# A change to a kernel

A Trainium2 kernel in raw Bass. Each change is traced through the code before it is run; then its result is given, and at the end why.

## The inputs

From the reference program:

~~~python
kernel_name = 'mk_decoder_preln_d1_seqx_r8_7d9250'
~~~

The reference program's inputs, by name, type and shape:

~~~text
x: float32 [8, 128, 128]
ctx_1024: float32 [8, 128, 128]
mask_BxS2_if1: int32 [8, 128]
L0_attn_w_qkv: float32 [128, 384]
L0_attn_w_proj: float32 [128, 128]
L0_attn_b_proj: float32 [128]
L0_xattn_Wq: float32 [128, 128]
L0_xattn_Wk: float32 [128, 128]
L0_xattn_Wv: float32 [128, 128]
L0_xattn_Wo: float32 [128, 128]
L0_ffn_w_gate: float32 [128, 8]
L0_ffn_w1: float32 [8, 128, 256]
L0_ffn_w3: float32 [8, 128, 256]
L0_ffn_w2: float32 [8, 256, 128]
~~~

## The kernel

This version passes the check below. Parts that the changes do not touch are left out, as marked.

~~~python
from contextlib import ExitStack
import concourse.bass as bass
from concourse import mybir
ALU = mybir.AluOpType
ACT = mybir.ActivationFunctionType
AX = mybir.AxisListType
F32 = mybir.dt.float32
BF16 = mybir.dt.bfloat16
I32 = mybir.dt.int32
U32 = mybir.dt.uint32
P = 128
NB = 8
NH = 16
DH = P // NH
GH = 4
NU = NH // GH
NA = 2 * NB
UNITS = NA * NU
LEAD_UNITS = 9
LEAD_PREP = 6
START = 4
FIRST = START - LEAD_PREP
LAG = 2
FIRST_WEIGHTS = 12
PR = 3
NE = 8
NHID = 256
NC = NHID // P
HB = NB // 2
SLOTS = 6
QK_ROWS = DH * SLOTS
ROWS = 96
ONES = 0x3F803F80
PAD_ROW = 48
SHIFT_ROW = 64
BIG = 1e30
EPS = 1e-5
SCALE = float(DH) ** -0.5
C_ID, C_CAUSAL, C_COS, C_SIN, C_IOTA, C_HALF = 0, P, 2 * P, 3 * P, 4 * P, 4 * P + NE
NCONST = 4 * P + 2 * NE
def decoder_block(nc, x, ctx_in, mask, w_qkv, w_proj, b_proj, wq, wk, wv, wo, w_gate, w1, w3, w2, const, out):
    with ExitStack() as stack:
        def sb(name, shape, dt):
            return stack.enter_context(nc.sbuf_tensor(name, shape, dt))
        def psum(name):
            return stack.enter_context(nc.psum_tensor(name, [P, 512], F32))
        def sem(name):
            return stack.enter_context(nc.semaphore(name))
        bank_a = [psum("bank_a0"), psum("bank_a1")]
        bank_b = [psum("bank_b0"), psum("bank_b1")]
        bank_r = [psum("bank_r0"), psum("bank_r1")]
        bank_m = psum("bank_m")
# ... lines 53 to 57 left out
        sin_t = consts[:, C_SIN:C_SIN + P]
        iota = consts[:, C_IOTA:C_IOTA + NE]
        minus_half = consts[:, C_HALF:C_HALF + NE]
        ident_h = sb("ident_h", [P, P], BF16)
        causal_h = sb("causal_h", [P, P], BF16)
# ... lines 63 to 70 left out
        wxT = sb("wxT", [P, 4, P], F32)
        gate_sb = sb("gate_sb", [P, NE], F32)
        w1_sb = sb("w1_sb", [P, NE, NHID], F32)
        w3_sb = sb("w3_sb", [P, NE, NHID], F32)
        w2_sb = sb("w2_sb", [P, NE, NC, P], F32)
        res = sb("res", [P, NB, P], F32)
        ctx_sb = sb("ctx_sb", [P, NB, P], F32)
# ... lines 78 to 100 left out
        neg_max_h = sb("neg_max_h", [P, 2, 2, NH], BF16)
        shift = sb("shift", [2 * NH, 2, P], BF16)
        nan_fix = sb("nan_fix", [P, 4, NH], F32)
        probs = sb("probs", [P, PR, GH * P], F32)
        r_sb = sb("r_sb", [P, GH * P], F32)
        rden = sb("rden", [P, NH], F32)
        attn_o = sb("attn_o", [P, P], F32)
        attn_oT = sb("attn_oT", [P, P], F32)
        logits = sb("logits", [P, NB, NE], F32)
        top = sb("top", [P, NB, 8], F32)
        top_i = sb("top_i", [P, NB, 8], U32)
        top_f = sb("top_f", [P, NB, 2], F32)
        gap = sb("gap", [P, NB], F32)
        e_gap = sb("e_gap", [P, NB], F32)
        gden = sb("gden", [P, NB], F32)
        prob1 = sb("prob1", [P, NB], F32)
        prob2 = sb("prob2", [P, NB], F32)
        pick1 = sb("pick1", [P, NB, NE], F32)
        pick2 = sb("pick2", [P, NB, NE], F32)
        gates = sb("gates", [P, NB, NE], F32)
        hid = q_room[:, 0:2, :].bitcast(F32).rearrange("p r (c t) -> p r c t", c=NC)
        silu_sb = q_room[:, 2, :].bitcast(F32).rearrange("p (c t) -> p c t", c=NC)
        scratch = nc.dram_tensor("scratch", (NA, 2, P, SLOTS, P), BF16, kind="Internal").ap()
        in_const, in_mask, in_wqkv, in_ctx = sem("in_const"), sem("in_mask"), sem("in_wqkv"), sem("in_ctx")
        in_wx, in_proj, in_gate, in_w13, in_w2 = sem("in_wx"), sem("in_proj"), sem("in_gate"), sem("in_w13"), sem("in_w2")
        in_x = [sem("in_x0"), sem("in_x1")]
        const_h = sem("const_h")
        q_zero = [sem(f"q_zero{b}") for b in range(NB)]
        k_zero, k_ones = sem("k_zero"), sem("k_ones")
        qx_zero, qx_ones = sem("qx_zero"), sem("qx_ones")
        v_zero, v_one = [sem("v_zero0"), sem("v_zero1")], sem("v_one")
        w_swapped, turn_ready, turned = sem("w_swapped"), sem("turn_ready"), sem("turned")
        stats_done, rstd_done, veps_done = sem("stats_done"), sem("rstd_done"), sem("veps_done")
        xn1_done, xn_done, bias_added = sem("xn1_done"), sem("xn_done"), sem("bias_added")
        x1T_ready, x1T_taken = sem("x1T_ready"), sem("x1T_taken")
        qkv_ready, rope_done, v_ready, v_taken = sem("qkv_ready"), sem("rope_done"), sem("v_ready"), sem("v_taken")
        sum_done, hi_done, rest_done, mid_done, lo_done, rep_done = (
            sem("sum_done"), sem("hi_done"), sem("rest_done"), sem("mid_done"), sem("lo_done"), sem("rep_done"))
        qkvx_ready, hix_done, vx_taken = sem("qkvx_ready"), sem("hix_done"), sem("vx_taken")
        restx_done, midx_done, lox_done, repx_done = sem("restx_done"), sem("midx_done"), sem("lox_done"), sem("repx_done")
        written = [sem(f"written{n}") for n in range(NA)]
        stacked = [sem(f"stacked{n}") for n in range(NA)]
        shifted = [sem(f"shifted{n}") for n in range(NA)]
        sa_ready, max_done = sem("sa_ready"), sem("max_done")
        nmh_done, nmT_ready, nmT_taken, nan_done = sem("nmh_done"), sem("nmT_ready"), sem("nmT_taken"), sem("nan_done")
        sb_ready, exp_done, masked, pv_done = sem("sb_ready"), sem("exp_done"), sem("masked"), sem("pv_done")
        r_taken, rT_ready, norm_done = sem("r_taken"), sem("rT_ready"), sem("norm_done")
        oT_ready, oT_taken, proj_ready, res_done = sem("oT_ready"), sem("oT_taken"), sem("proj_ready"), sem("res_done")
        xT_ready, xT_taken = sem("xT_ready"), sem("xT_taken")
        gate_ready, logits_taken, gap_done, e_gap_done, gates_done = (
            sem("gate_ready"), sem("logits_taken"), sem("gap_done"), sem("e_gap_done"), sem("gates_done"))
        top_done, pick_done = sem("top_done"), sem("pick_done")
        up_ready, silu_done, hid_done, down_ready, y_taken = (
            sem("up_ready"), sem("silu_done"), sem("hid_done"), sem("down_ready"), sem("y_taken"))
        out_done = sem("out_done")
        CHUNKS = 2 * NE
        items = []
        for k in range(CHUNKS + 1):
            if k < CHUNKS:
                items += [("up", k, c) for c in range(NC)]
            if k >= 1:
                items.append(("down", k - 1, 0))
        TAIL = NA + 2
        tail_steps = [(n, g) for n in range(NA, TAIL) for g in range(NU)]
        QX_CLEAR = 6
        GATE_STEP, GATE_ITEM = (NB + HB + 2, 1), 4
        def items_behind(n, g):
            if (n, g) not in tail_steps:
                return []
            at = tail_steps.index((n, g))
            return items[at:at + 1] if at < len(tail_steps) - 1 else items[at:]
        start_banks = [bank_b[0], bank_b[1], bank_r[0], bank_r[1]]
        block = stack.enter_context(nc.Block())
        @block.sync
        def _(sp):
            for half in range(2):
                sp.dma_start(res[:, half * HB:(half + 1) * HB, :],
                             x[half * HB:(half + 1) * HB].rearrange("b t c -> t b c")).then_inc(in_x[half], 16)
                if half == 0:
                    sp.dma_start(consts[:], const).then_inc(in_const, 16)
                    sp.dma_start(wqkv_sb[:], w_qkv).then_inc(in_wqkv, 16)
            sp.dma_start(mask_i[:], mask).then_inc(in_mask, 16)
            for i, w in enumerate((wq, wk, wv, wo)):
                sp.dma_start(wx_sb[:, i, :], w).then_inc(in_wx, 16)
            sp.dma_start(ctx_sb[:], ctx_in.rearrange("b t c -> t b c")).then_inc(in_ctx, 16)
            sp.dma_start(wproj_sb[:], w_proj).then_inc(in_proj, 16)
            sp.dma_start(bias_sb[:], b_proj.rearrange("(o c) -> o c", o=1).to_broadcast([P, P])).then_inc(in_proj, 16)
            sp.dma_start(gate_sb[:], w_gate).then_inc(in_gate, 16)
            def read_rows(n, q_to):
                sp.wait_ge(written[n], 16)
                for t, to in enumerate((q_to, k_rows)):
                    sp.dma_start(to[0:QK_ROWS, n % NB, :, :],
                                 scratch[n, t].rearrange("(h d) s t -> (d s) h t", d=DH)).then_inc(stacked[n], 16)
# ... lines 194 to 199 left out
            def write_parts(n):
                tile = parts[:, n % 2] if n < NB else parts_x[:, n % 2]
                sp.wait_ge(lo_done if n < NB else lox_done, n % NB + 1)
                sp.wait_ge(rep_done if n < NB else repx_done, n % NB + 1)
                sp.dma_start(scratch[n].rearrange("a p s t -> p a (s t)"),
                             tile[:, 0:2 * SLOTS, :].rearrange("p (a s) t -> p a (s t)", a=2)).then_inc(written[n], 16)
            def put_shift(n):
                sp.wait_ge(nmT_taken, n + 1)
                sp.wait_ge(sa_ready, NU * (n + 1))
                rows = q_rows if n < NB else qx_rows
                sp.dma_start(rows[SHIFT_ROW:SHIFT_ROW + 2, n % NB, :, :], shift[:, n % 2, :])\
                    .then_inc(shifted[n], 16)
            def stack_self(p):
                sp.wait_ge(q_zero[p], 1)
                read_rows(p, q_rows)
            for p in range(START - 1):
                stack_self(p)
            for n in range(FIRST, NA):
                if 0 <= n + 1 < NA:
                    put_shift(n + 1)
                if START - 1 <= n - 2 + LEAD_PREP < NB:
                    stack_self(n - 2 + LEAD_PREP)
                b = n - 4
                if 0 <= b < NB:
                    if b == 0:
                        sp.wait_ge(qx_zero, NB)
                        sp.dma_start(qx_rows[PAD_ROW:PAD_ROW + 1, :, :, :],
                                     one_rows[0:1].unsqueeze(1).to_broadcast([1, NB * NH // 4, 4 * P]))\
                            .then_inc(qx_ones, 16)
                    sp.wait_ge(sb_ready, NU * (b + 1))
                    read_rows(NB + b, qx_rows)
                e = 2 * (n - FIRST_WEIGHTS)
                if 0 <= e < NE:
                    sp.dma_start(w1_sb[:, e:e + 2, :], w1[e:e + 2].rearrange("e d h -> d e h")).then_inc(in_w13, 16)
                    sp.dma_start(w3_sb[:, e:e + 2, :], w3[e:e + 2].rearrange("e d h -> d e h")).then_inc(in_w13, 16)
                    sp.dma_start(w2_sb[:, e:e + 2], w2[e:e + 2].rearrange("e (c p) d -> p e c d", p=P)).then_inc(in_w2, 16)
                if n - 1 + LEAD_PREP < NB:
                    write_parts(n - 1 + LEAD_PREP)
                if 0 <= n - 3 < NB:
                    write_parts(NB + n - 3)
            for half in range(2):
                sp.wait_ge(y_taken, NE * (half + 1))
                sp.dma_start(out[half * HB:(half + 1) * HB].rearrange("b t c -> t b c"),
                             res[:, half * HB:(half + 1) * HB, :]).then_inc(out_done, 16)
            sp.wait_ge(out_done, 32)
        @block.tensor
        def _(pe):
            def transpose_x1(half, bank):
                for i in range(HB):
                    pe.wait_ge(xn1_done, half * HB + i + 1)
                    mm = pe.transpose(bank[:, i * P:(i + 1) * P], xn1[:, half * HB + i, :], ident)
                mm.then_inc(x1T_ready, 1)
            def project_qk(p, bank):
                for i, w in enumerate((wqkv_sb[:, 0:P], wqkv_sb[:, P:2 * P], wswap[:, 0:P], wswap[:, P:2 * P])):
                    mm = pe.matmul(bank[:, i * P:(i + 1) * P], w, x1T[:, p, :], start=True, stop=True)
                mm.then_inc(qkv_ready, 1)
            def project_v(half, bank):
                for i in range(HB):
                    mm = pe.matmul(bank[:, i * P:(i + 1) * P], x1T[:, half * HB + i, :], wqkv_sb[:, 2 * P:3 * P],
                                   start=True, stop=True)
                mm.then_inc(v_ready, 1)
            def turn(i):
                if i == 0:
                    pe.wait_ge(in_ctx, 16)
                    pe.wait_ge(v_taken, 2)
                else:
                    pe.wait_ge(turned, i)
                if i == 2:
                    pe.wait_ge(in_wx, 64)
                for j in range(4):
                    src = wx_sb[:, j, :] if i == 2 else ctx_sb[:, 4 * i + j, :]
                    mm = pe.transpose(bank_m[:, j * P:(j + 1) * P], src, ident)
                mm.then_inc(turn_ready, 1)
            def scores_a(u):
                n, g = divmod(u, NU)
                b = n % NB
                if g == 0:
                    pe.wait_ge(stacked[n], 32)
                if u == 0:
                    pe.wait_ge(k_ones, 32)
                if u == NB * NU:
                    pe.wait_ge(qx_ones, 16)
                q = q_rows if n < NB else qx_rows
                if u < 2:
                    pe.wait_ge(v_taken if u else x1T_taken, 1)
                else:
                    pe.wait_ge(max_done, u - 1)
                bank = bank_a[u % 2]
                for j in range(GH):
                    h = g * GH + j
                    mm = pe.matmul(bank[:, j * P:(j + 1) * P], q[:, b, h, :], k_rows[:, b, h, :],
                                   start=(n < NB or j == 0), stop=(n < NB), skip_group_check=True)
                if n >= NB:
                    mm = pe.matmul(bank[:, :], ident_h[:], causal_h[:].unsqueeze(1).to_broadcast([P, GH, P]),
                                   start=False, stop=True, skip_group_check=True)
                mm.then_inc(sa_ready, 1)
            def scores_b(u):
                n, g = divmod(u, NU)
                b = n % NB
                if g == 0:
                    pe.wait_ge(shifted[n], 16)
                if u >= 2:
                    pe.wait_ge(exp_done, u - 1)
                q = q_rows if n < NB else qx_rows
                for j in range(GH):
                    h = g * GH + j
                    mm = pe.matmul(bank_b[u % 2][:, j * P:(j + 1) * P], k_rows[:, b, h, :], q[:, b, h, :],
                                   start=True, stop=True)
                mm.then_inc(sb_ready, 1)
            def product_v(u):
                n, g = divmod(u, NU)
                if g == 0:
                    if n == 0:
                        pe.wait_ge(v_one, 2)
                    if n < NB:
                        pe.wait_ge(v_taken, n // HB + 1)
                    else:
                        pe.wait_ge(vx_taken, n - NB + 1)
                    if n >= 2:
                        pe.wait_ge(r_taken, n - 1)
                if n < NB:
                    pe.wait_ge(exp_done, u + 1)
                else:
                    pe.wait_ge(masked, u - NB * NU + 1)
                for j in range(GH):
                    mm = pe.matmul(bank_r[n % 2][32 * j:32 * j + 32, g * P:(g + 1) * P],
                                   v_aug[:, n % NB, g * GH + j, :], probs[:, u % PR, j * P:(j + 1) * P],
                                   start=True, stop=True)
                mm.then_inc(pv_done, 1)
            def max_transpose(n):
                pe.wait_ge(nmh_done, n + 1)
                if n == 0:
                    pe.wait_ge(const_h, 1)
                pe.transpose(bank_n[0:2 * NH, 0:P // 2].bitcast(BF16),
                             neg_max_h[:, n % 2, :, :].rearrange("p a h -> p (a h)"), ident_h[:]).then_inc(nmT_ready, 1)
            def up(k, c):
                half, e = divmod(k, NE)
                if k == 0 and c == 0:
                    pe.wait_ge(in_w13, 16 * NE)
                    pe.wait_ge(max_done, UNITS)
                    pe.wait_ge(exp_done, UNITS)
                if k >= 1:
                    pe.wait_ge(silu_done, NC * (k - 1) + c + 1)
                    pe.wait_ge(hid_done, NC * (k - 1) + c + 1)
                if e == 0 and c == 0:
                    pe.wait_ge(xT_taken, NB + HB * (half + 1))
                rhs = x3T[:, half * HB:(half + 1) * HB, :].rearrange("p b t -> p (b t)")
                pe.matmul(bank_a[c][:, :], w1_sb[:, e, c * P:(c + 1) * P], rhs, start=True, stop=True)
                pe.matmul(bank_b[c][:, :], w3_sb[:, e, c * P:(c + 1) * P], rhs, start=True, stop=True)\
                    .then_inc(up_ready, 1)
            def down(k):
                if k == 0:
                    pe.wait_ge(in_w2, 16 * NE // 2)
                    pe.wait_ge(r_taken, NA)
                if k >= 2:
                    pe.wait_ge(y_taken, k - 1)
                pe.wait_ge(hid_done, NC * (k + 1))
                for bb in range(HB):
                    for c in range(NC):
                        mm = pe.matmul(bank_r[k % 2][:, bb * P:(bb + 1) * P], hid[:, k % 2, c, bb * P:(bb + 1) * P],
                                       w2_sb[:, k % NE, c, :], start=(c == 0), stop=(c == NC - 1))
                mm.then_inc(down_ready, 1)
            pe.wait_ge(in_const, 16)
            transpose_x1(0, bank_a[0])
            pe.wait_ge(in_wqkv, 16)
            pe.wait_ge(w_swapped, 1)
            pe.wait_ge(x1T_taken, 1)
            for p in range(START):
                project_qk(p, start_banks[p])
            transpose_x1(1, bank_m)
            project_v(0, bank_a[1])
            pe.wait_ge(x1T_taken, 2)
            project_v(1, bank_m)
            for u in range(LEAD_UNITS + FIRST * NU):
                scores_a(u)
            for n in range(FIRST, TAIL):
                for g in range(NU):
                    u = n * NU + g
                    if 0 <= u + LEAD_UNITS < UNITS:
                        scores_a(u + LEAD_UNITS)
                    if 0 <= u < UNITS:
                        scores_b(u)
                    if 0 <= u - LAG < UNITS:
                        product_v(u - LAG)
                    if g == 0 and 2 <= n <= NA + 1:
                        pe.wait_ge(oT_taken, n - 1)
                        if n == 2:
                            pe.wait_ge(in_proj, 32)
                        pe.matmul(bank_m[:, 0:P], attn_oT[:], wproj_sb[:] if n - 2 < NB else wxT[:, 3, :],
                                  start=True, stop=True).then_inc(proj_ready, 1)
                    if g == 0:
                        if 0 <= n + 1 < NA:
                            if n - 1 + LEAD_PREP < NB:
                                pe.wait_ge(rope_done, n + LEAD_PREP)
# ... lines 394 to 398 left out
                            max_transpose(n + 1)
                    if n == -1 and g >= 1:
                        turn(g - 1)
                    if g == 2:
                        if n + LEAD_PREP < NB:
                            if n + 1 >= 0:
                                pe.wait_ge(nmT_taken, n + 2)
                            project_qk(n + LEAD_PREP, bank_n)
                        if 1 <= n <= NA:
                            if n == 1:
                                pe.wait_ge(turned, 3)
                            if n >= 2:
                                pe.wait_ge(res_done, n - 1)
                            pe.wait_ge(r_taken, n)
                            for i in range(GH):
                                mm = pe.transpose(bank_m[:, i * P:(i + 1) * P], r_sb[:, i * P:(i + 1) * P], ident)
                            mm.then_inc(rT_ready, 1)
                        if n >= 2:
                            if n + 1 < NA:
                                pe.wait_ge(nmT_taken, n + 2)
                            else:
                                pe.wait_ge(logits_taken, n - NB - 2)
                            pe.wait_ge(xn_done, n - 1)
                            pe.transpose(bank_n[:, P:2 * P], xn[:, n % 2, :], ident).then_inc(xT_ready, 1)
                    if g == 3:
                        if 1 <= n <= NA:
                            pe.wait_ge(norm_done, n)
                            pe.transpose(bank_m[:, 0:P], attn_o[:], ident).then_inc(oT_ready, 1)
                        if n + LEAD_PREP < NB:
                            if n >= 2:
                                pe.wait_ge(rope_done, n + LEAD_PREP + 1)
                        elif n + 1 < NA:
                            pe.wait_ge(nmT_taken, n + 2)
                        if 0 <= n - 2 < NB:
                            m = n - 2
                            pe.wait_ge(xT_taken, m + 1)
                            pe.matmul(bank_n[:, 0:P], wxT[:, 0, :], x2T[:, m % 2, :], start=True, stop=True)
                            pe.matmul(bank_n[:, P:2 * P], wxT[:, 1, :], ctxT[:, m, :], start=True, stop=True)
                            pe.matmul(bank_n[:, 2 * P:3 * P], ctxT[:, m, :], wxT[:, 2, :], start=True, stop=True)\
                                .then_inc(qkvx_ready, 1)
                        if n - 2 >= NB:
                            m = n - 2 - NB
                            if n == NB + 2:
                                pe.wait_ge(in_gate, 16)
                            if m >= 1:
                                pe.wait_ge(logits_taken, m)
                            pe.wait_ge(xT_taken, n - 1)
                            pe.matmul(bank_n[:, 0:NE], x3T[:, m, :], gate_sb[:], start=True, stop=True)\
                                .then_inc(gate_ready, 1)
                    for kind, k, c in items_behind(n, g):
                        if kind == "up":
                            up(k, c)
                        else:
                            down(k)
        @block.scalar
        def _(act):
            def clear(rows, b, done):
                act.memzero(rows[:, b].rearrange("p h t -> p (h t)")).then_inc(done, 1)
            def copy_x1T(half, bank):
                act.wait_ge(x1T_ready, half + 1)
                act.activation(x1T[:, half * HB:(half + 1) * HB, :], bank[:, :].rearrange("p (b t) -> p b t", b=HB), ACT.Copy)\
                    .then_inc(x1T_taken, 1)
            def copy_v(half, bank):
                act.wait_ge(v_ready, half + 1)
                act.wait_ge(v_zero[half], 1)
                act.activation(v_aug[:, half * HB:(half + 1) * HB, :, 0:DH],
                               bank[:, :].rearrange("p (b h d) -> p b h d", b=HB, d=DH), ACT.Copy).then_inc(v_taken, 1)
            def hi_self(p):
                act.wait_ge(sum_done, p + 1)
                if p >= 2:
                    act.wait_ge(written[p - 2], 16)
                act.activation(parts[:, p % 2, 0:9:8, :], qk_f[:, p % 2], ACT.Copy).then_inc(hi_done, 1)
            def mid_self(p):
                act.wait_ge(rest_done, p + 1)
                act.activation(parts[:, p % 2, 3:8:4, :], rest[:, p % 2], ACT.Copy).then_inc(mid_done, 1)
            def hi_cross(m):
                act.wait_ge(qkvx_ready, m + 1)
                act.wait_ge(pv_done, NU * (m + 1))
                act.activation(v_aug[:, m, :, 0:DH], bank_n[:, 2 * P:3 * P].rearrange("p (h d) -> p h d", h=NH), ACT.Copy)\
                    .then_inc(vx_taken, 1)
                if m >= 2:
                    act.wait_ge(written[NB + m - 2], 16)
                act.activation(parts_x[:, m % 2, 0:9:8, :], bank_n[:, 0:2 * P].rearrange("p (a t) -> p a t", a=2), ACT.Copy)\
                    .then_inc(hix_done, 1)
            def mid_cross(m):
                act.wait_ge(restx_done, m + 1)
                act.activation(parts_x[:, m % 2, 3:8:4, :], rest_x[:, m % 2], ACT.Copy).then_inc(midx_done, 1)
            def write_start(n):
                tile = parts[:, n % 2]
                act.wait_ge(lo_done, n + 1)
                act.wait_ge(rep_done, n + 1)
                act.dma_start(scratch[n].rearrange("a p s t -> p a (s t)"),
                             tile[:, 0:2 * SLOTS, :].rearrange("p (a s) t -> p a (s t)", a=2)).then_inc(written[n], 16)
            def take_max(n):
                act.wait_ge(nmT_ready, n + 1)
                if n >= 2:
                    act.wait_ge(shifted[n - 2], 16)
                act.activation(shift[:, n % 2, :], bank_n[0:2 * NH, 0:P // 2].bitcast(BF16), ACT.Copy).then_inc(nmT_taken, 1)
            def exp_gap(half):
                hs = slice(half * HB, (half + 1) * HB)
                act.wait_ge(gap_done, half + 1)
                act.activation(e_gap[:, hs], gap[:, hs], ACT.Exp).then_inc(e_gap_done, 1)
            def silu(k, c):
                act.wait_ge(up_ready, NC * k + c + 1)
                if k >= 1:
                    act.wait_ge(hid_done, NC * (k - 1) + c + 1)
                elif c == 0:
                    act.wait_ge(sb_ready, NB * NU)
                act.activation(silu_sb[:, c, :], bank_a[c][:, :], ACT.Silu).then_inc(silu_done, 1)
            for b in range(2, 5):
                clear(k_rows, b, k_zero)
            act.memzero(v_aug[:, 0:HB].rearrange("p b h c -> p (b h c)")).then_inc(v_zero[0], 1)
            for b in range(1, 3):
                clear(q_rows, b, q_zero[b])
            copy_x1T(0, bank_a[0])
            hi_self(0)
            mid_self(0)
            hi_self(1)
            write_start(0)
            mid_self(1)
            copy_x1T(1, bank_m)
            copy_v(0, bank_a[1])
            write_start(1)
            hi_self(2)
            copy_v(1, bank_m)
            mid_self(2)
            hi_self(3)
            write_start(2)
            for n in range(FIRST, TAIL):
                for g in range(NU):
                    u = n * NU + g
                    if 0 <= u < UNITS:
                        act.wait_ge(sb_ready, u + 1)
                        if u >= PR:
                            act.wait_ge(pv_done, u - PR + 1)
                        act.activation(probs[:, u % PR, :], bank_b[u % 2][:, :], ACT.Exp, scale=SCALE)\
                            .then_inc(exp_done, 1)
                    if n == -1 and g >= 1:
                        act.wait_ge(turn_ready, g)
                        act.activation(wxT[:] if g == 3 else ctxT[:, 4 * (g - 1):4 * g, :],
                                       bank_m[:, :].rearrange("p (a t) -> p a t", a=4), ACT.Copy).then_inc(turned, 1)
                    if g == 0 and 0 <= n + 1 < NA:
                        take_max(n + 1)
                    if g == 1:
                        if 1 <= n <= NA:
                            act.wait_ge(pv_done, NU * n)
                            if n >= 2:
                                act.wait_ge(rT_ready, n - 1)
                            act.activation(r_sb[:], bank_r[(n - 1) % 2][:, :], ACT.Copy).then_inc(r_taken, 1)
                        if 0 <= n - 1 + LEAD_PREP < NB:
                            mid_self(n - 1 + LEAD_PREP)
                        if 0 <= n - 3 < NB:
                            mid_cross(n - 3)
                    if g == 2:
                        if n >= 2:
                            m = n - 2
                            act.wait_ge(xT_ready, m + 1)
                            if 2 <= m < NB:
                                act.wait_ge(qkvx_ready, m - 1)
                            act.activation(x2T[:, m % 2, :] if m < NB else x3T[:, m - NB, :], bank_n[:, P:2 * P],
                                           ACT.Copy).then_inc(xT_taken, 1)
                    if g == 3:
                        if 1 <= n <= NA:
                            act.wait_ge(oT_ready, n)
                            if n >= 2:
# ... lines 564 to 571 left out
                    for kind, k, c in items_behind(n, g):
                        if (kind, k) == ("down", GATE_ITEM):
                            exp_gap(1)
                        if kind == "up":
                            silu(k, c)
        @block.vector
        def _(dve):
            steps = [0]
            dve_step = sem("dve_step")
            def then(ins):
                steps[0] += 1
                ins.then_inc(dve_step, 1)
                dve.wait_ge(dve_step, steps[0])
            def repeat(tile):
                by8 = tile.rearrange("p (a s) t -> p a s t", a=2)
                dve.tensor_copy(by8[:, :, 1:3, :], by8[:, :, 0:1, :].to_broadcast([P, 2, 2, P]))
                return dve.tensor_copy(tile[:, 5:12:6, :], tile[:, 3:8:4, :])
            def repeat_self(p):
                dve.wait_ge(mid_done, p + 1)
                repeat(parts[:, p % 2]).then_inc(rep_done, 1)
            def norm_stats(src, slot):
                then(dve.bn_stats(stats[:, slot, :], src))
                dve.bn_aggr(mv[:, slot, :], stats[:, slot, :]).then_inc(stats_done, 1)
            def normalise(dst, src, slot, done):
                dve.tensor_scalar(dst, src, mv[:, slot, 0:1], rstd[:, slot:slot + 1], ALU.subtract, ALU.mult)\
                    .then_inc(done, 1)
            def maximum(u):
                n, g = divmod(u, NU)
                dve.wait_ge(sa_ready, u + 1)
                if g == 0 and n >= 2:
                    dve.wait_ge(nmh_done, n - 1)
                    if n >= NB + 2:
                        dve.wait_ge(nan_done, n - 1 - NB)
                dve.tensor_reduce(neg_max[:, n % 2, g * GH:(g + 1) * GH],
                                  bank_a[u % 2][:, :].rearrange("p (h k) -> p h k", h=GH), AX.X, ALU.max, negate=True)\
                    .then_inc(max_done, 1)
            def split_max(n):
                dve.wait_ge(max_done, NU * (n + 1))
                if n >= 2:
                    dve.wait_ge(nmT_ready, n - 1)
                then(dve.tensor_copy(neg_max_h[:, n % 2, 0, :], neg_max[:, n % 2, :]))
                dve.tensor_tensor(neg_max_h[:, n % 2, 1, :], neg_max[:, n % 2, :], neg_max_h[:, n % 2, 0, :],
                                  ALU.subtract).then_inc(nmh_done, 1)
                if n >= NB:
                    if n >= NB + 4:
                        dve.wait_ge(norm_done, n - 3)
                    dve.tensor_scalar(nan_fix[:, n % 4, :], neg_max[:, n % 2, :], 1e10, 0.0, ALU.mult, ALU.mult)\
                        .then_inc(nan_done, 1)
            def rope(p, bank):
                dve.wait_ge(qkv_ready, p + 1)
                if p >= 2:
                    dve.wait_ge(sum_done, p - 1)
                v = bank[:, :].rearrange("p (a t) -> p a t", a=4)
                dve.tensor_tensor(rot[:, p % 2], v[:, 0:2, :], cos_t.unsqueeze(1).to_broadcast([P, 2, P]), ALU.mult)
                dve.tensor_tensor(rot_sw[:, p % 2], v[:, 2:4, :], sin_t.unsqueeze(1).to_broadcast([P, 2, P]), ALU.mult)\
                    .then_inc(rope_done, 1)
            def rest_self(p):
                dve.wait_ge(sum_done, p + 1)
                dve.wait_ge(hi_done, p + 1)
                if p >= 2:
                    dve.wait_ge(lo_done, p - 1)
                dve.tensor_tensor(rest[:, p % 2], qk_f[:, p % 2], parts[:, p % 2, 0:9:8, :],
                                   ALU.subtract).then_inc(rest_done, 1)
            def divide(n):
                dve.wait_ge(rT_ready, n + 1)
                v = bank_m[:, :].rearrange("p (h c) -> p h c", c=32)
                then(dve.reciprocal(rden[:], v[:, :, DH]))
                if n >= NB:
                    dve.wait_ge(nan_done, n - NB + 1)
                    then(dve.tensor_tensor(rden[:], rden[:], nan_fix[:, n % 4, :], ALU.add))
                if n >= 1:
                    dve.wait_ge(oT_ready, n)
                dve.tensor_tensor(attn_o[:].rearrange("p (h d) -> p h d", h=NH), v[:, :, 0:DH],
                                  rden[:].unsqueeze(2).to_broadcast([P, NH, DH]), ALU.mult).then_inc(norm_done, 1)
            def add_residual(n):
                b = n % NB
                dve.wait_ge(proj_ready, n + 1)
                if n % HB == 0 and n < NB:
                    dve.wait_ge(bias_added, n // HB + 1)
                if n >= NB:
                    dve.wait_ge(res_done, n - NB + 1)
                dve.tensor_tensor(res[:, b, :], bank_m[:, 0:P], res[:, b, :], ALU.add).then_inc(res_done, 1)
                dve.wait_ge(res_done, n + 1)
                norm_stats(res[:, b, :], NB + n)
            def two_largest(b):
                dve.wait_ge(logits_taken, b + 1)
                then(dve.max(out=top[:, b, :], in_=logits[:, b, :]))
                dve.max_index(out=top_i[:, b, :], in_max=top[:, b, :], in_values=logits[:, b, :]).then_inc(top_done, 1)
            def picks(half):
                hs = slice(half * HB, (half + 1) * HB)
                wide = [P, HB, NE]
                dve.wait_ge(top_done, HB * (half + 1))
                dve.tensor_tensor(gap[:, hs], top[:, hs, 1], top[:, hs, 0], ALU.subtract).then_inc(gap_done, 1)
                then(dve.tensor_copy(top_f[:, hs, :], top_i[:, hs, 0:2]))
                for i, pick in enumerate((pick1, pick2)):
                    dve.tensor_tensor(pick[:, hs, :], iota.unsqueeze(1).to_broadcast(wide),
                                      top_f[:, hs, i].unsqueeze(2).to_broadcast(wide), ALU.is_equal).then_inc(pick_done, 1)
            def gate_values(half):
                hs = slice(half * HB, (half + 1) * HB)
                wide = [P, HB, NE]
                dve.wait_ge(e_gap_done, half + 1)
                dve.wait_ge(pick_done, 2 * (half + 1))
                then(dve.tensor_scalar(gden[:, hs], e_gap[:, hs], 1.0, None, ALU.add))
                then(dve.reciprocal(prob1[:, hs], gden[:, hs]))
                dve.tensor_tensor(pick1[:, hs, :], pick1[:, hs, :], prob1[:, hs].unsqueeze(2).to_broadcast(wide), ALU.mult)
                then(dve.tensor_tensor(prob2[:, hs], e_gap[:, hs], prob1[:, hs], ALU.mult))
                then(dve.tensor_tensor(pick2[:, hs, :], pick2[:, hs, :], prob2[:, hs].unsqueeze(2).to_broadcast(wide), ALU.mult))
                dve.tensor_tensor(gates[:, hs, :], pick1[:, hs, :], pick2[:, hs, :], ALU.add).then_inc(gates_done, 1)
            def hidden(k, c):
                dve.wait_ge(silu_done, NC * k + c + 1)
                if k == 0 and c == 0:
                    dve.wait_ge(sb_ready, NB * NU)
                if k >= 2 and c == 0:
                    dve.wait_ge(down_ready, k - 1)
                dve.tensor_tensor(hid[:, k % 2, c, :], bank_b[c][:, :], silu_sb[:, c, :], ALU.mult).then_inc(hid_done, 1)
            def add_expert(k):
                half, e = divmod(k, NE)
                dve.wait_ge(down_ready, k + 1)
                if e == 0:
                    dve.wait_ge(gates_done, half + 1)
                    dve.wait_ge(res_done, NB + HB * (half + 1))
                if k >= 1:
                    dve.wait_ge(y_taken, k)
                for bb in range(HB):
                    b = half * HB + bb
                    ins = dve.scalar_tensor_tensor(out=res[:, b, :], in0=bank_r[k % 2][:, bb * P:(bb + 1) * P],
                                                   scalar=gates[:, b, e:e + 1], in1=res[:, b, :],
                                                   op0=ALU.mult, op1=ALU.add)
                ins.then_inc(y_taken, 1)
            dve.memset(one_rows[:].bitcast(U32), ONES)
            for b in range(2):
                dve.memset(k_rows[:, b].bitcast(U32), 0).then_inc(k_zero, 1)
            dve.memset(q_rows[:, 0].bitcast(U32), 0).then_inc(q_zero[0], 1)
            dve.wait_ge(in_x[0], 16)
            for b in range(HB):
                norm_stats(res[:, b, :], b)
            dve.wait_ge(in_const, 16)
            dve.wait_ge(in_wqkv, 16)
            src = wqkv_sb[:, 0:2 * P].rearrange("p (h s j) -> p h s j", s=2, j=DH // 2)
# ... lines 711 to 715 left out
            dve.wait_ge(in_mask, 16)
            dve.tensor_scalar(pad_rows[:], mask_i[:], 0.0, -BIG, ALU.is_equal, ALU.mult).then_inc(const_h, 1)
            dve.wait_ge(rstd_done, 1)
            for b in range(HB):
# ... lines 720 to 740 left out
            dve.memset(v_aug[:, HB:NB, :, DH], 1.0).then_inc(v_one, 1)
            for u in range(LEAD_UNITS + FIRST * NU):
                maximum(u)
            for n in range(FIRST, TAIL):
                for g in range(NU):
                    u = n * NU + g
                    if 0 <= u + LEAD_UNITS < UNITS:
                        maximum(u + LEAD_UNITS)
                    if g == 3 and 0 <= n + 2 < NA:
                        split_max(n + 2)
                    if g == 0 and 2 <= n <= NA + 1:
                        add_residual(n - 2)
                    if g == 1:
# ... lines 754 to 758 left out
                    if g == 2:
                        if 1 <= n <= NA:
                            divide(n - 1)
                        if 0 <= n - 1 + LEAD_PREP < NB:
# ... lines 763 to 768 left out
                    if g == 3:
# ... lines 770 to 776 left out
                        if n - 2 >= NB:
                            m = n - 2 - NB
                            dve.wait_ge(gate_ready, m + 1)
                            dve.tensor_copy(logits[:, m, :], bank_n[:, 0:NE]).then_inc(logits_taken, 1)
                            two_largest(m)
                            if m % HB == HB - 1:
# ... lines 783 to 785 left out
                    for kind, k, c in items_behind(n, g):
                        if (kind, k) == ("down", GATE_ITEM):
                            gate_values(1)
                        if kind == "up":
                            hidden(k, c)
                        else:
                            add_expert(k)
        @block.gpsimd
        def _(pool):
            def clear(rows, b, done):
                pool.memset(rows[:, b].bitcast(U32), 0).then_inc(done, 1)
            def inverse_std(slots, count):
                pool.wait_ge(stats_done, slots.stop)
                pool.tensor_scalar(veps[:, slots], mv[:, slots, 1], EPS, 1.0, ALU.add, ALU.mult).then_inc(veps_done, 1)
                pool.wait_ge(veps_done, count)
                pool.tensor_tensor(rstd[:, slots], veps[:, slots], minus_half[:, 0:slots.stop - slots.start], ALU.pow)\
                    .then_inc(rstd_done, 1)
            def sum_self(p):
                pool.wait_ge(rope_done, p + 1)
                if p >= 2:
                    pool.wait_ge(hi_done, p - 1)
                    pool.wait_ge(rest_done, p - 1)
                pool.tensor_tensor(qk_f[:, p % 2], rot[:, p % 2], rot_sw[:, p % 2], ALU.add).then_inc(sum_done, 1)
            def rest_self(p):
                pool.wait_ge(sum_done, p + 1)
                pool.wait_ge(hi_done, p + 1)
                if p >= 2:
                    pool.wait_ge(lo_done, p - 1)
                pool.tensor_tensor(rest[:, p % 2], qk_f[:, p % 2], parts[:, p % 2, 0:9:8, :],
                                   ALU.subtract).then_inc(rest_done, 1)
            def lo_self(p):
                pool.wait_ge(rest_done, p + 1)
                pool.wait_ge(mid_done, p + 1)
                pool.tensor_tensor(parts[:, p % 2, 4:7:2, :], rest[:, p % 2], parts[:, p % 2, 3:8:4, :], ALU.subtract).then_inc(lo_done, 1)
# ... lines 820 to 832 left out
            lo_self(2)
            for n in range(FIRST, TAIL):
                for g in range(NU):
                    u = n * NU + g
                    if NB * NU <= u < UNITS:
                        pool.wait_ge(exp_done, u + 1)
                        pool.affine_select(out=probs[:, u % PR, :], in_=probs[:, u % PR, :], compare_op=ALU.is_ge,
                                           fill=0.0, base=0, pattern=[[0, GH], [1, P]], channel_multiplier=-1)\
                            .then_inc(masked, 1)
                    if g == 0 and n >= 2:
                        inverse_std(slice(NB + n - 2, NB + n - 1), 2 + n - 1)
                    if g == 1:
                        if 0 <= n - 1 + LEAD_PREP < NB:
                            lo_self(n - 1 + LEAD_PREP)
                        if 0 <= n - 3 < NB:
                            m = n - 3
                            pool.wait_ge(midx_done, m + 1)
                            pool.tensor_tensor(parts_x[:, m % 2, 4:7:2, :], rest_x[:, m % 2], parts_x[:, m % 2, 3:8:4, :],
                                               ALU.subtract).then_inc(lox_done, 1)
                    if g == 3 and n + LEAD_PREP < NB:
                        sum_self(n + LEAD_PREP)
                        rest_self(n + LEAD_PREP)
# ... lines 855 to 857 left out
                    if g == 3 and n in (0, 1):
                        if n == 0:
                            pool.wait_ge(in_proj, 32)
                            pool.wait_ge(xn1_done, NB)
                        hs = slice(n * HB, (n + 1) * HB)
                        pool.tensor_tensor(res[:, hs, :], res[:, hs, :], bias_sb[:].unsqueeze(1).to_broadcast([P, HB, P]),
                                           ALU.add).then_inc(bias_added, 1)
_INS = ['x', 'ctx_1024', 'mask_BxS2_if1', 'L0_attn_w_qkv', 'L0_attn_w_proj', 'L0_attn_b_proj',
# ... lines 866 to 881 left out
def kernel(**inputs):
# ... lines 883 to 889 left out
    for name, a in named:
        arrays[f"in_{name}_dram"] = a
        args.append(nc.dram_tensor(f"in_{name}_dram", a.shape, _mybir.dt.from_np(a.dtype), kind="ExternalInput").ap())
    args.append(nc.dram_tensor("out_0_dram", (NB, P, P), _mybir.dt.float32, kind="ExternalOutput").ap())
# ... lines 894 to 897 left out
~~~

## The check

Each version is built for the chip and then run in the instruction-level simulator with its race detector on. The run must end, and the outputs must be finite and agree with the reference within bounds. A version can fail by a data race, a semaphore race, a deadlock, NaN or inf, wrong values, a read of memory that it has not written, or a refusal by the build. The simulator fills memory that was never written with NaN and refuses most reads of bytes that still belong to an earlier tile. The race detector takes semaphore waits and drains, with what follows from them, as order. Queue order serves between TensorE's matmuls and transposes, except in the row-tile case below; on another engine it does not order a compute instruction's write after an earlier compute instruction's read, whatever the distance. It also counts as data races, when nothing orders them, two engines on one PSUM bank and 32-partition quadrant, reads included; two matmuls from different row tiles of one tiling mode into one bank and quadrant; and two Pool instructions in which different Q7 cores both read or both write the same 16 partitions, the cores being counted from each operand's start partition. A wait on an engine's compute instruction covers its earlier compute instructions. Most reads of SBUF or PSUM bytes last written under another tensor's name are refused, padding included.

## Change 1, to the kernel above

~~~diff
--- before.py
+++ after.py
@@ -122,7 +122,8 @@
         silu_sb = q_room[:, 2, :].bitcast(F32).rearrange("p (c t) -> p c t", c=NC)
         scratch = nc.dram_tensor("scratch", (NA, 2, P, SLOTS, P), BF16, kind="Internal").ap()
         in_const, in_mask, in_wqkv, in_ctx = sem("in_const"), sem("in_mask"), sem("in_wqkv"), sem("in_ctx")
-        in_wx, in_proj, in_gate, in_w13, in_w2 = sem("in_wx"), sem("in_proj"), sem("in_gate"), sem("in_w13"), sem("in_w2")
+        in_wx, in_proj, in_gate = sem("in_wx"), sem("in_proj"), sem("in_gate")
+        in_w = [sem(f"in_w{i}") for i in range(NE // 2)]
         in_x = [sem("in_x0"), sem("in_x1")]
         const_h = sem("const_h")
         q_zero = [sem(f"q_zero{b}") for b in range(NB)]
@@ -154,14 +155,18 @@
             sem("up_ready"), sem("silu_done"), sem("hid_done"), sem("down_ready"), sem("y_taken"))
         out_done = sem("out_done")
         CHUNKS = 2 * NE
+        EARLY = 2
         items = []
         for k in range(CHUNKS + 1):
             if k < CHUNKS:
                 items += [("up", k, c) for c in range(NC)]
-            if k >= 1:
-                items.append(("down", k - 1, 0))
+            if k >= EARLY:
+                items.append(("down", k - EARLY, 0))
+        items.append(("down", CHUNKS - 1, 0))
         TAIL = NA + 2
-        tail_steps = [(n, g) for n in range(NA, TAIL) for g in range(NU)]
+        tail_steps = [(NA - 2 + i // 2, i % 2 * 2) for i in range(EARLY * NC)] + [(n, g) for n in range(NA, TAIL) for g in range(NU)]
+        def up_banks(k, c):
+            return (bank_a[0], bank_a[1]) if k < EARLY else (bank_a[c], bank_b[c])
         QX_CLEAR = 6
         GATE_STEP, GATE_ITEM = (NB + HB + 2, 1), 4
         def items_behind(n, g):
@@ -230,9 +235,9 @@
                     read_rows(NB + b, qx_rows)
                 e = 2 * (n - FIRST_WEIGHTS)
                 if 0 <= e < NE:
-                    sp.dma_start(w1_sb[:, e:e + 2, :], w1[e:e + 2].rearrange("e d h -> d e h")).then_inc(in_w13, 16)
-                    sp.dma_start(w3_sb[:, e:e + 2, :], w3[e:e + 2].rearrange("e d h -> d e h")).then_inc(in_w13, 16)
-                    sp.dma_start(w2_sb[:, e:e + 2], w2[e:e + 2].rearrange("e (c p) d -> p e c d", p=P)).then_inc(in_w2, 16)
+                    sp.dma_start(w1_sb[:, e:e + 2, :], w1[e:e + 2].rearrange("e d h -> d e h")).then_inc(in_w[e // 2], 16)
+                    sp.dma_start(w3_sb[:, e:e + 2, :], w3[e:e + 2].rearrange("e d h -> d e h")).then_inc(in_w[e // 2], 16)
+                    sp.dma_start(w2_sb[:, e:e + 2], w2[e:e + 2].rearrange("e (c p) d -> p e c d", p=P)).then_inc(in_w[e // 2], 16)
                 if n - 1 + LEAD_PREP < NB:
                     write_parts(n - 1 + LEAD_PREP)
                 if 0 <= n - 3 < NB:
@@ -334,22 +339,24 @@
                              neg_max_h[:, n % 2, :, :].rearrange("p a h -> p (a h)"), ident_h[:]).then_inc(nmT_ready, 1)
             def up(k, c):
                 half, e = divmod(k, NE)
+                if k < NE and e % 2 == 0 and c == 0:
+                    pe.wait_ge(in_w[e // 2], 48)
                 if k == 0 and c == 0:
-                    pe.wait_ge(in_w13, 16 * NE)
                     pe.wait_ge(max_done, UNITS)
+                if k == EARLY and c == 0:
                     pe.wait_ge(exp_done, UNITS)
-                if k >= 1:
-                    pe.wait_ge(silu_done, NC * (k - 1) + c + 1)
-                    pe.wait_ge(hid_done, NC * (k - 1) + c + 1)
+                last = NC * k + c - (0 if k < EARLY or (k == EARLY and c == 0) else 1)
+                if last >= 1:
+                    pe.wait_ge(silu_done, last)
+                    pe.wait_ge(hid_done, last)
                 if e == 0 and c == 0:
                     pe.wait_ge(xT_taken, NB + HB * (half + 1))
                 rhs = x3T[:, half * HB:(half + 1) * HB, :].rearrange("p b t -> p (b t)")
-                pe.matmul(bank_a[c][:, :], w1_sb[:, e, c * P:(c + 1) * P], rhs, start=True, stop=True)
-                pe.matmul(bank_b[c][:, :], w3_sb[:, e, c * P:(c + 1) * P], rhs, start=True, stop=True)\
+                pe.matmul(up_banks(k, c)[0][:, :], w1_sb[:, e, c * P:(c + 1) * P], rhs, start=True, stop=True)
+                pe.matmul(up_banks(k, c)[1][:, :], w3_sb[:, e, c * P:(c + 1) * P], rhs, start=True, stop=True)\
                     .then_inc(up_ready, 1)
             def down(k):
                 if k == 0:
-                    pe.wait_ge(in_w2, 16 * NE // 2)
                     pe.wait_ge(r_taken, NA)
                 if k >= 2:
                     pe.wait_ge(y_taken, k - 1)
@@ -504,7 +511,7 @@
                     act.wait_ge(hid_done, NC * (k - 1) + c + 1)
                 elif c == 0:
                     act.wait_ge(sb_ready, NB * NU)
-                act.activation(silu_sb[:, c, :], bank_a[c][:, :], ACT.Silu).then_inc(silu_done, 1)
+                act.activation(silu_sb[:, c, :], up_banks(k, c)[0][:, :], ACT.Silu).then_inc(silu_done, 1)
             for b in range(2, 5):
                 clear(k_rows, b, k_zero)
             act.memzero(v_aug[:, 0:HB].rearrange("p b h c -> p (b h c)")).then_inc(v_zero[0], 1)
@@ -683,7 +690,7 @@
                     dve.wait_ge(sb_ready, NB * NU)
                 if k >= 2 and c == 0:
                     dve.wait_ge(down_ready, k - 1)
-                dve.tensor_tensor(hid[:, k % 2, c, :], bank_b[c][:, :], silu_sb[:, c, :], ALU.mult).then_inc(hid_done, 1)
+                dve.tensor_tensor(hid[:, k % 2, c, :], up_banks(k, c)[1][:, :], silu_sb[:, c, :], ALU.mult).then_inc(hid_done, 1)
             def add_expert(k):
                 half, e = divmod(k, NE)
                 dve.wait_ge(down_ready, k + 1)
~~~

### Trace

1. Diff, hunk by hunk.
 - Semaphores: `in_w13` and `in_w2` go; `in_w[0..3]` come.
 - Schedule: `EARLY = 2`. `down(k)` now sits behind `up(k+2, 1)` in `items`. Four steps are put in front of `tail_steps`. `up_banks` puts chunks 0 and 1 on bank_a[0] and bank_a[1].
 - SP: the w1, w3 and w2 loads of an expert pair all increment `in_w[e // 2]`.
 - PE `up`: new weight wait, `exp_done` wait moved to k = 2, new `last` count, banks from `up_banks`. `down`: `in_w2` wait removed.
 - ACT `silu` and DVE `hidden`: operands taken from `up_banks`.

2. Constants: NB = 8, NA = 16, NU = 4, UNITS = 64, HB = 4, NC = 2, NE = 8, TAIL = 18. `tail_steps` is (14,0), (14,2), (15,0), (15,2), then (16,0) to (17,3): 12 steps. `items` is up(0,0), up(0,1), up(1,0), up(1,1), up(2,0), up(2,1), down 0, up(3,0), up(3,1), down 1, up(4,0), and so on. At k = 16 the loop adds down 14, and the extra line adds down 15. Every down occurs once. Step (17,3) takes `items[11:]`.

3. Are weights present before use? SP issues pair 0 at n = 12 up to pair 3 at n = 15. Three DMAs on one semaphore give 48, and `pe.wait_ge(in_w[e // 2], 48)` waits for the full sum, which no partial mix of three 16s can reach. `down(k)` follows `up(k, 0)` on PE, so w2 is covered by the same wait. For k >= 8 all four waits are already past. This closes.

4. Is bank_a free at (14,0)? The last `scores_a(63)` is issued at u = 54, step (13,2), and `maximum(63)` at the same step on DVE. `pe.wait_ge(max_done, UNITS)` covers both readers and writers. bank_b is still in use by `scores_b`, but chunks 0 and 1 avoid it. At k = 2, c = 0, `exp_done >= 64` guards bank_b. Closed by those two waits.

5. Does `last` protect the banks? up(0,0): 0, no wait. up(0,1): 1, up(1,0): 2, up(1,1): 3, so each early item waits for the previous silu and hidden, which share the two banks. up(2,0): 4 - 0 = 4, so all early readers are done. up(2,1): 5 - 1 = 4, covering hidden(1,1), the last reader of bank_a[1]. up(3,0): 5, covering item (2,0) on the same pair. A middle trip, up(9,1): 19 - 1 = 18, covering (8,1), the ninth chunk's second item. The matmuls write [P, 512] fp32, one whole bank, legal. No bank conflict here.

6. Is `x3T` ready for the early start? up(0,0) waits `xT_taken >= 12`. ACT makes the 12th at m = 11, n = 13, g = 2, which lies before (14,0). up(8,0) waits for 16, made at (17,2), and it is issued in (17,3). That order holds.

7. Is `q_room` free for `hid` and `silu_sb` at n = 14? `silu(0,0)` and `hidden(0,0)` wait `sb_ready >= 32`, which is the end of the self units that read `q_rows`. The declaration of `q_room` is left out; the printed waits name the self units only. Nothing printed contradicts this.

8. Do the early items stall their queues? At (14,0) DVE runs `add_residual(12)`, then `hidden(0,0)`, which needs `silu_done >= 1`, hence ACT after `take_max(15)`, hence PE's `max_transpose(15)`. That needs `nmh_done >= 16`, made by `split_max(15)` at (13,3). PE then issues up(0,0). No cycle. At (14,2) PE waits `xn_done >= 13`, and DVE has only `hidden(0,0)` before it. No cycle at (14,2) either; (15,0) and (15,2) have the same shape.

9. Now (16,0): index 4, so `items[4]` = up(2,0). DVE runs `add_residual(14)` and then `hidden(2, 0)`. Its guard is unchanged: `if k >= 2 and c == 0: dve.wait_ge(down_ready, k - 1)`, that is `down_ready >= 1`. The increment comes from `down(0)`, which is `items[6]`, step (16,2). Formerly down 0 stood in front of up(2,0); now it stands two steps behind. Can PE reach down(0) while DVE stands there?

10. PE after up(2,0): at (16,1) it does `product_v(63)` and up(2,1), whose waits (`silu_done`, `hid_done` >= 4) are met. At (16,2), before `items_behind`, it passes `res_done >= 15` (made by `add_residual(14)`), `r_taken >= 16` from ACT at (16,1), and `logits_taken >= 6` from (15,3). For the last-named group it then meets `pe.wait_ge(xn_done, n - 1)`, that is `xn_done >= 15`, ahead of the transpose of `xn[:, n % 2, :]`. Only after it does `down(0)` come.

11. Who makes the 15th `xn_done`? The xn line is among lines left out, but its place is bounded. The 15th normalisation is of residual 14, for which `res` and the statistics come from `add_residual(14)` on DVE at (16,0), and `rstd` from Pool's `inverse_std` at (16,0). `normalise` is a DVE helper. On DVE the printed code between `add_residual` and `if g == 1:` has no xn write, and the g == 0 step then goes straight to `items_behind`. So it can only be issued at (16,1) or later, behind `hidden(2, 0)`. The Trainium skill's PSUM page describes VectorE's queue as strict FIFO, so it cannot pass the waiting instruction.

12. The cycle: DVE `hidden(2,0)` waits for `down(0)`; PE `down(0)` stands behind the wait on `xn_done >= 15`; that increment stands on DVE behind `hidden(2,0)`. ACT does not break it: its `silu(2,0)` completes, and at (16,2) it waits `xT_ready >= 15`, which also stands behind the same PE wait. No other printed line increments `down_ready`.

13. Without interleaved work the new order would do: from step (17,3) on, up(k,1) needs only `hid_done >= 2k`, down(k-2) needs `hid_done >= 2(k-1)` and `y_taken >= k-3`, all earlier. The fault arises only from the steps interleaved at n = 16.

14. Weighing: banks, weights and `x3T` close by their waits. The cycle at (16,0) to (16,2) holds on every schedule, since it consists of queue order and unmet waits alone, and no race is seen ahead of it. The forecast is that the run stops there with the engines waiting on each other. The one unprinted line, the xn normalisation, is fixed in place by its inputs.

Verdict before the run: it deadlocks (chance of passing: 4 in 100).

### Result

The version deadlocked.

~~~text
DeadlockException: Deadlock detected!
simulate(): machine quiescent with 11 timeline(s) still parked — deadlock:
  Core 0: DVE waits for PE, PE waits for DVE.
  Core 0: DVE is stuck at I-3301 (TensorTensor, kernel.py:693): down_ready (Sem234) is 0 and must be >= 1. PE I-1735 (Matmult, kernel.py:366) would add 1, but comes 9 instructions after I-1725, where PE is stuck; 15 more instructions would add to it.
  Core 0: PE is stuck at I-1725 (Matmult, kernel.py:429): xn_done (Sem136) is 14 and must be >= 15. DVE I-3304 (TensorScalarPtr, kernel.py:603) would add 1, but comes 2 instructions after I-3301, where DVE is stuck; 1 more instruction would add to it.
  Core 0: PL is stuck at I-3760 (TensorScalarPtr, kernel.py:806): stats_done (Sem132) is 23 and must be >= 24. DVE I-3337 (BNStatsAggregate, kernel.py:601) would add 1, but comes 22 instructions after I-3301, where DVE is stuck.
  Core 0: ACT is stuck at I-2510 (Activation, kernel.py:565): xT_ready (Sem222) is 14 and must be >= 15. PE I-1725 (Matmult, kernel.py:429) would add 1, b
~~~

## Trying a fix

Steps 9 to 12 found it: DVE's `down_ready` 0 against 1 is `hidden(2,0)`, PE's `xn_done` 14 against 15 the transpose before `down(0)`. `down(0)` must precede `up(2,0)`; at (16,0) its `r_taken >= 16` would deadlock, while `bank_r[0]` needs only 15.

~~~diff
--- before.py
+++ after.py
@@ -159,8 +159,8 @@
         items = []
         for k in range(CHUNKS + 1):
+            if k >= EARLY:
+                items.append(("down", k - EARLY, 0))
             if k < CHUNKS:
                 items += [("up", k, c) for c in range(NC)]
-            if k >= EARLY:
-                items.append(("down", k - EARLY, 0))
         items.append(("down", CHUNKS - 1, 0))
         TAIL = NA + 2
@@ -357,6 +357,6 @@
                     .then_inc(up_ready, 1)
             def down(k):
-                if k == 0:
-                    pe.wait_ge(r_taken, NA)
+                if k < 2:
+                    pe.wait_ge(r_taken, NA - 1 + k)
                 if k >= 2:
                     pe.wait_ge(y_taken, k - 1)
~~~

`down(k - 2)` now precedes `up(k, 0)`, so `hidden(k, 0)` waits for work already queued. `down(0)` at (16,0) needs `r_taken >= 15`, made at (15,1); `down(1)` at (16,3) needs 16, made at (16,1). The new risk is `add_expert(0)` at (16,0), whose `gates_done >= 1` likely comes from a left-out line at (14,1). `down(4)` stays in (17,3), behind the second half's gap. The queues then close, so a pass is expected. Chance of passing: 88 in 100.

The patched version passed the check.

The patched version passed the simulator; it was not run on a chip. The patch cures the fault, and neither hunk was tested alone. The try's "must precede" was too strong: to break this cycle, `down(0)` only has to stand on PE ahead of the `xn_done >= 15` wait at (16,2). By the printed waits, a place at (16,1), between up(2,0) and up(2,1), would also do; that order was not run. The run bears out that `gates_done` is raised in time, though the forecast guessed its left-out line. The early chunks 0 and 1 stay; up(2,0) moves from (16,0) to (16,1). A third `hid` slot might keep the changed order, but that rests on the left-out `q_room` declaration.

## Why change 1 failed

The deciding rule is in-order issue on each engine: a waiting instruction holds back all that follows it in its queue. The Trainium skill's PSUM page gives it for VectorE and has TensorE's matmuls start in program order (only weight loads may be pulled ahead), and the message shows it. Before the change down(0) preceded up(2,0) in `items`, so the guard in `hidden(2, 0)` waited for work that PE had already passed. A chip would likely hang too, since the skill's page on debugging hangs lists unsatisfiable waits as a cause; not run.

The trace in hindsight. Steps 9 to 12 decided the case and hold: the message prints the two waits that they name on DVE and PE, and ACT at `xT_ready`. Step 11 rested on left-out lines for the place of the xn write; the message settles it, putting I-3304 behind I-3301. Step 7 rested on the unprinted `q_room` declaration; the deadlock itself does not settle that, while the patched version, which keeps that overlay, passed the simulator. Pool's stop at `stats_done`, which the trace did not name, follows from the same DVE stall. No second fault showed.

To carry over. When work items are reordered in a list that several engines walk alongside other per-step work, take each unchanged wait and check that the increment it needs is not behind an instruction that itself waits, directly or through other engines, for something that the stalled engine issues only after that wait. A wait for that engine's earlier work is harmless.
